# Windowed token attention, sigmoid attention and a top-2 expert feed-forward layer

A Trainium2 kernel in raw Bass, and a series of changes to it. Each change is traced through the code, then its result is given.

The kernel handles 8 batches as 4 pairs: PE transposes tokens into PSUM, projects them and scores 9-wide windows, while DVE, ACT and Pool form the softmax bands and a normalisation into `xn_all`. A second stage takes one batch at a time: the sync engine stages `xn_all` into two `xs` slots, PE forms keys, queries, scores and values, ACT applies the sigmoid, and DVE forms the low halves of the split operands and the residuals. A last stage routes each token to two of 16 experts and walks 12 chunks of 496 columns. PSUM banks and buffers are handed between engines by counting semaphores, and DVE orders most of its own dependent steps through `dve_step`.

## The inputs

The reference program's inputs, by name, type and shape:

~~~text
x: float32 [8, 750, 64]
L0_tok_W_qry: float32 [64, 64]
L0_tok_W_key: float32 [64, 64]
L0_tok_v: float32 [64]
L0_tok_b: float32 [64]
L0_attn_q_weight: float32 [64, 64]
L0_ffn_gate_w: float32 [64, 16]
L0_ffn_gate_b: float32 [16]
L0_ffn_w1: float32 [16, 64, 128]
L0_ffn_w2: float32 [16, 64, 128]
L0_ffn_w3: float32 [16, 128, 64]
~~~

## The kernel

This version passes the check below. Parts that the changes do not touch are left out, as marked.

~~~python
from contextlib import ExitStack
import concourse.bass as bass
from concourse import mybir
F32 = mybir.dt.float32
F32R = mybir.dt.float32r
ALU = mybir.AluOpType
ACT = mybir.ActivationFunctionType
AX = mybir.AxisListType
NB, L, C = 8, 750, 64
WIN = 9
NW = L - WIN + 1
TW, NT = 108, 7
TL = NW - (NT - 1) * TW
KW = TW + WIN - 1
NPAIR = NB // 2
NWP = NT * TW
HALF = NW // 2
NQ = 372
BK = 4 * TW
SEG = 84
QW = 764
KXW = SEG * WIN
E, HID = 16, 128
TOK = NB * NW
CH, NCH = 496, 12
TOKP = CH * NCH
C_HALF = 4
YT = CH // 4
GB = NB // 2
NPE = E // 2
BIG = 3.0e38
AHEAD, DMA_AHEAD = 1, 16
def tile_n(t):
    return TW if t < NT - 1 else TL
def build(nc, x, wq_tok, wk_tok, v_tok, b_tok, q_weight, gate_w, gate_b, w1, w2, w3, out):
# ... lines 36 to 109 left out
    d_t = at("d_t", [NT * E, NB, TW])
    assert place[0] <= t_end
    place[0] = a_base
    sil = [at(f"sil{k}", [HID, CH]) for k in range(2)]
# ... lines 114 to 119 left out
    fin = at("fin", [YT, 4, C])
    assert place[0] <= tail_base
    h2_d = nc.dram_tensor("h2_d", [TOKP, C], F32).ap()
    dt_d = nc.dram_tensor("dt_d", [E, TOKP], F32).ap()
    ps = ctx.enter_context(nc.psum_tensor("ps", [128, 8, 512], F32))
    def sem(name):
        return ctx.enter_context(nc.semaphore(name))
    tok_loaded, w_loaded, pool_const, dve_const, act_const = (
        sem(n) for n in ("tok_loaded", "w_loaded", "pool_const", "dve_const", "act_const"))
    sums_read = sem("sums_read")
    w_split = sem("w_split")
    x_loaded = [sem(f"x_loaded{p}") for p in range(NPAIR)]
    xt_ps, xt_sb, q_ps, q_sb, k_ps, k_sb = (sem(n) for n in ("xt_ps", "xt_sb", "q_ps", "q_sb", "k_ps", "k_sb"))
    sum_done, tanh_done, sc_ps, sc_sb, sct_ps, wt_copied = (
        sem(n) for n in ("sum_done", "tanh_done", "sc_ps", "sc_sb", "sct_ps", "wt_copied"))
    shifted, exp_done, wt_ready, band_ready, bt_ps = (
        sem(n) for n in ("shifted", "exp_done", "wt_ready", "band_ready", "bt_ps"))
    bt_sb, h_ps, h_sb = (sem(n) for n in ("bt_sb", "h_ps", "h_sb"))
    mean_ready, sq_ready, var_ready, rstd_ready, xn_ready = (
        sem(n) for n in ("mean_ready", "sq_ready", "var_ready", "rstd_ready", "xn_ready"))
    xs_loaded, kt_ps, khi_sb, klo_sb, qq_ps, qhi_sb, qlo_sb = (
        sem(n) for n in ("xs_loaded", "kt_ps", "khi_sb", "klo_sb", "qq_ps", "qhi_sb", "qlo_sb"))
    s_ps, sig_done, av_done, o_sb, ot_ps, h2_ready, h2_stored = (
        sem(n) for n in ("s_ps", "sig_done", "av_done", "o_sb", "ot_ps", "h2_ready", "h2_stored"))
    mean2, sq2, var2, rstd2, xn2_ready, x2t_ps, x2hi_sb, x2_ready, x3_stored = (
        sem(n) for n in ("mean2", "sq2", "var2", "rstd2", "xn2_ready", "x2t_ps", "x2hi_sb", "x2_ready", "x3_stored"))
    gate_ps, gate_sb, b_init, routed, rw_ready, disp_ready, dt_ps, dt_sb, dt_stored = (
        sem(n) for n in ("gate_ps", "gate_sb", "b_init", "routed", "rw_ready", "disp_ready", "dt_ps", "dt_sb",
                         "dt_stored"))
    pad_stored = sem("pad_stored")
    h_ready, sil_done, prod_done, out_done, scale_done, add_done, y_done, fin_done = (
        sem(n) for n in ("h_ready", "sil_done", "prod_done", "out_done", "scale_done", "add_done", "y_done",
                         "fin_done"))
    db_loaded = [sem(f"db_loaded{k}") for k in range(4)]
    h2_loaded, out_stored = sem("h2_loaded"), sem("out_stored")
    dve_step, pool_step = sem("dve_step"), sem("pool_step")
    out_rows = out.rearrange("b n c -> (b n) c")
    N_TOK_LOADS, N_W_LOADS = 2 * 2 + 2, 2 * 5 + 2
    block = ctx.enter_context(nc.Block())
    @block.sync
    def _(sp):
# ... lines 161 to 167 left out
        def load(dst, src):
            sp.dma_start(dst, src).then_inc(w_loaded, 16)
        for half in halves:
            load(qw_f[half, 0:C], q_weight)
            load(qw_f[half, C:128], q_weight)
            load(gw_f[half, :], gate_w)
            for w, dst in ((w1, w_f[0]), (w2, w_f[1])):
                load(dst[half, :].rearrange("d (e h) -> d e h", h=HID), w.rearrange("e d h -> d e h"))
        load(gb_row[:], gate_b.rearrange("(a e) -> a e", a=1).broadcast_to([TW, E]))
        load(w3_s[:], w3.rearrange("e h o -> h e o"))
        def stage_in(b, par):
            sp.wait_ge(xs_loaded, b * 32)
            for k in range(2):
                sp.dma_start(xs[par][:, :, k, :], xn_all[:, bass.ds(b, 1), :, :].rearrange("p a t c -> p (a t) c")
                             ).then_inc(xs_loaded, 16)
        def store_h2(b):
            sp.wait_ge(h2_ready, b + 1)
            rows = h2_d[bass.ds(b * NW, (NT - 1) * TW), :].rearrange("(t p) c -> p t c", p=TW)
            sp.dma_start(rows, h2_s[:, 0:NT - 1, :]).then_inc(h2_stored, 16)
            sp.dma_start(h2_d[bass.ds(b * NW + (NT - 1) * TW, TL), :], h2_s[0:TL, NT - 1, :]).then_inc(h2_stored, 16)
        def store_x3(b):
            sp.wait_ge(x2_ready, b + 1)
            sp.dma_start(x3[:, bass.ds(b * NW, NW)].bitcast(F32), x2_s[:, 0:NW].bitcast(F32)).then_inc(x3_stored, 16)
        def step(b, par, more, tail, lag):
            if lag:
                store_x3(b - 2)
            if tail:
                store_h2(b - 1)
            if more:
                sp.wait_ge(av_done, (b + 1) * NT)
                stage_in(b + 2, par)
        sp.wait_ge(sums_read, 1)
        sp.wait_ge(xn_ready, 1)
        sp.wait_ge(xt_sb, NPAIR)
        sp.wait_ge(k_ps, NPAIR)
        stage_in(0, 0)
        stage_in(1, 1)
        sp.wait_ge(xn_ready, NPAIR)
        sp.wait_ge(b_init, 1)
        sp.dma_start(h2_d[TOK:TOKP, :], zrow[0:TOKP - TOK, :]).then_inc(pad_stored, 16)
        sp.dma_start(dt_d[:, TOK:TOKP], zrow[:, 0:TOKP - TOK]).then_inc(pad_stored, 16)
        step(0, 0, True, False, False)
        step(1, 1, True, True, False)
        with sp.Fori(0, 2) as i:
            step(i * 2 + 2, 0, True, True, True)
            step(i * 2 + 3, 1, True, True, True)
        step(6, 0, False, True, True)
        step(7, 1, False, True, True)
        def store_dt(g):
            sp.wait_ge(dt_sb, g + 1)
            for b in range(g * GB, (g + 1) * GB):
                rows = bass.AP(dt_d.tensor, dt_d.offset + b * NW, [[TW, NT - 1], [TOKP, E], [1, TW]])
                sp.dma_start(rows, d_t[0:(NT - 1) * E, b, :]).then_inc(dt_stored, 16)
                sp.dma_start(dt_d[:, b * NW + (NT - 1) * TW:(b + 1) * NW],
                             d_t[(NT - 1) * E:NT * E, b, 0:TL]).then_inc(dt_stored, 16)
        def load_db(c, p):
            src = dt_d[2 * p:2 * p + 2, bass.ds(c * CH, CH)].unsqueeze(1).broadcast_to([2, C, CH])
            sp.dma_start(db[p % 4][:], src).then_inc(db_loaded[p % 4], 16)
        def load_h2(c):
            rows = h2_d[bass.ds(c * CH, CH), :].rearrange("(j p) c -> p j c", p=YT)
            sp.dma_start(h2_c[:, :, :], rows).then_inc(h2_loaded, 16)
# ... lines 229 to 270 left out
    def _(pool):
# ... lines 272 to 292 left out
        nc.gpsimd.affine_select(out=band[:], in_=band[:], compare_op=ALU.is_ge, fill=0.0, base=WIN - 1,
                                pattern=[[-1, 13 * WIN]], channel_multiplier=1).then_inc(pool_const, 1)
        def norm_a(p):
            h = h_all[:, bass.ds(p * 2, 2), :, :].rearrange("q b t c -> q (b t) c")
            pool.wait_ge(mean_ready, p + 1)
            nc.gpsimd.tensor_tensor(ln_c[:], h, ln_s[:, 0, :].unsqueeze(2).broadcast_to([TW, 2 * NT, C]),
                                    ALU.subtract).then_inc(pool_step, 1)
            pool.wait_ge(pool_step, p + 1)
            nc.gpsimd.tensor_tensor(ln_sq[:], ln_c[:], ln_c[:], ALU.mult).then_inc(sq_ready, 1)
        def bands(p):
            pool.wait_ge(wt_ready, p + 1)
            if p:
                pool.wait_ge(bt_ps, p * 4)
            m = band[:].rearrange("q (u r) -> q u r", r=WIN).unsqueeze(1).broadcast_to([TW, NT, 13, WIN])
            for b in range(2):
                f = wt[:, b, :, :].unsqueeze(2).broadcast_to([TW, NT, 13, WIN])
                nc.gpsimd.tensor_tensor(band_a[:, b * NT:(b + 1) * NT, :].rearrange("q n (u r) -> q n u r", r=WIN),
                                        f, m, ALU.mult).then_inc(band_ready, 1)
        def rstd_a(p):
            pool.wait_ge(var_ready, p + 1)
            nc.gpsimd.tensor_tensor(ln_s[:, 3, :], ln_s[:, 2, :], neg_half[:], ALU.pow).then_inc(rstd_ready, 1)
        for p in range(NPAIR):
            bands(p)
            if p > 1:
                rstd_a(p - 2)
            if p > 0:
                norm_a(p - 1)
        rstd_a(NPAIR - 2)
        norm_a(NPAIR - 1)
        rstd_a(NPAIR - 1)
        def centre(b):
            pool.wait_ge(mean2, b + 1)
            nc.gpsimd.tensor_tensor(bn_c[:], h2_s[:], bn_s[:, 0, :].unsqueeze(2).broadcast_to([TW, NT, C]),
                                    ALU.subtract).then_inc(pool_step, 1)
            pool.wait_ge(pool_step, b + NPAIR + 1)
            nc.gpsimd.tensor_tensor(bn_sq[:], bn_c[:], bn_c[:], ALU.mult).then_inc(sq2, 1)
        def normed(b):
            pool.wait_ge(var2, b + 1)
            nc.gpsimd.tensor_tensor(bn_s[:, 3, :], bn_s[:, 2, :], neg_half[:, 0:NT], ALU.pow).then_inc(rstd2, 1)
# ... lines 332 to 339 left out
        def chunk(c, first):
            for p in range(1, NPE):
                pool.wait_ge(scale_done, c * NPE + p + 1)
                pool.wait_ge(add_done, c * 7 + p - 1)
                if p < NPE - 1:
                    nc.gpsimd.tensor_tensor(acc[:], acc[:], res[p % 2][:], ALU.add).then_inc(add_done, 1)
                else:
                    if not first:
                        pool.wait_ge(y_done, c)
                    nc.gpsimd.tensor_tensor(acc_f[:], acc[:], res[p % 2][:], ALU.add).then_inc(add_done, 1)
# ... lines 350 to 357 left out
    def _(act):
        def twice(v):
            return v.rearrange("(a p b) -> a p b", a=1, b=1).broadcast_to([2, C, 1])
        halves = (slice(0, C), slice(C, 128))
        act.dma_start(b_col[:], twice(b_tok)).then_inc(tok_loaded, 16)
        act.dma_start(v_col[:], twice(v_tok)).then_inc(tok_loaded, 16)
        act.wait_ge(pool_const, 2)
        for half in halves:
            act.dma_start(wq_bd[half, half], wq_tok).then_inc(tok_loaded, 16)
            act.dma_start(wk_bd[half, half], wk_tok).then_inc(tok_loaded, 16)
        def tokens_out(p):
            act.wait_ge(xt_ps, p + 1)
            if p >= 2:
                act.wait_ge(k_ps, p - 1)
            bank = 6 * (p % 2)
            act.copy(x_t[:, p % 2, 0:BK], ps[:, bank, 0:BK])
            act.copy(x_t[:, p % 2, BK:L], ps[:, bank + 1, 0:L - BK]).then_inc(xt_sb, 1)
        def projected(p):
            act.wait_ge(q_ps, p + 1)
            if p == 0:
                act.wait_ge(tok_loaded, N_TOK_LOADS * 16)
            nc.scalar.activation(qb[:, p, 8:8 + NW].rearrange("q (h n) -> q h n", h=2), ps[:, 2:4, 0:HALF],
                                 ACT.Identity, bias=b_col[:]).then_inc(q_sb, 1)
            act.wait_ge(k_ps, p + 1)
            act.copy(kx[:, p, 0:L].rearrange("q (h n) -> q h n", h=2), ps[:, 4:6, 0:L // 2]).then_inc(k_sb, 1)
        def exps(p):
            act.wait_ge(shifted, p + 1)
            nc.scalar.activation(wt[:], wt[:], ACT.Exp).then_inc(exp_done, 1)
        def tanhs(p, i):
            act.wait_ge(sum_done, p * 3 + i + 1)
            v = th[:, p % 2, :].rearrange("q (r n) -> q r n", n=QW)[:, 3 * i:3 * i + 3, 8:8 + NW]
            nc.scalar.activation(v, v, ACT.Tanh).then_inc(tanh_done, 1)
        def scores_out(p):
            act.wait_ge(sc_ps, p + 1)
            if p:
                act.wait_ge(sct_ps, p)
            act.copy(sc_s[:, 0:NW].rearrange("q (h n) -> q h n", h=2), ps[0:96, 0:2, 0:HALF]).then_inc(sc_sb, 1)
        def bands_out(p):
            for b in range(2):
                for k in range(2):
                    n = 4 - k
                    act.wait_ge(bt_ps, p * 4 + 2 * b + k + 1)
                    last = act.copy(band_t[:, 7 * b + 4 * k:7 * b + 4 * k + n, :].rearrange("q t n -> q (t n)"),
                                    ps[0:KW, 4 + 2 * b + k, 0:n * TW])
            last.then_inc(bt_sb, 1)
        def sums_out(p):
            act.wait_ge(h_ps, p + 1)
            act.copy(h_all[:, 2 * p:2 * p + 2, :, :].rearrange("q b t c -> q b (t c)"),
                     ps[0:TW, 4:6, 0:NT * C]).then_inc(h_sb, 1)
        tokens_out(0)
        tokens_out(1)
        projected(0)
        tokens_out(2)
        projected(1)
        tanhs(0, 0)
        tokens_out(3)
        projected(2)
        tanhs(0, 1)
        projected(3)
        tanhs(0, 2)
        for p in range(NPAIR):
            more = p + 1 < NPAIR
            if p > 0:
                exps(p - 1)
            if more:
                tanhs(p + 1, 0)
            if p > 1:
                sums_out(p - 2)
            if more:
                tanhs(p + 1, 1)
            scores_out(p)
            if p > 0:
                bands_out(p - 1)
            if more:
                tanhs(p + 1, 2)
            if p == 1:
                act.wait_ge(w_loaded, N_W_LOADS * 16)
                act.copy(qw_r[:], qw_f[:]).then_inc(act_const, 1)
                act.copy(gw_r[:, 0, :], gw_f[:]).then_inc(act_const, 1)
                for k in range(2):
                    act.copy(w_hi[k][:].rearrange("d e h -> d (e h)"), w_f[k][:]).then_inc(act_const, 1)
        exps(NPAIR - 1)
        sums_out(NPAIR - 2)
        def key_hi(b, par, bank=4):
            act.wait_ge(kt_ps, b + 1)
            act.copy(k_hi[par][:, 0:BK], ps[:, bank, 0:BK])
            act.copy(k_hi[par][:, BK:NW], ps[:, bank + 1, 0:NW - BK]).then_inc(khi_sb, 1)
        def query_hi(b, par, bank=4):
            act.wait_ge(qq_ps, b + 1)
            act.copy(q_s[par][:].rearrange("q (h n) -> q h n", h=2), ps[:, bank:bank + 2, 0:NQ]).then_inc(qhi_sb, 1)
        def sigmoid(b, par, j, tail):
            n = (par + j) % 2
            act.wait_ge(s_ps, b * NT + j + 1)
            if j >= 2 or tail:
                act.wait_ge(av_done, b * NT + j - 1)
            nc.scalar.activation(att[n][0:tile_n(j)], ps[0:tile_n(j), 2 * n:2 * n + 2, 0:NQ],
                                 ACT.Sigmoid).then_inc(sig_done, 1)
        def x2_hi(b, bank=4):
            act.wait_ge(x2t_ps, b + 1 + AHEAD)
            act.wait_ge(x3_stored, b * 16 + DMA_AHEAD)
            act.wait_ge(gate_ps, b + AHEAD)
            act.copy(x2_s[:, 0:BK], ps[:, bank, 0:BK])
            act.copy(x2_s[:, BK:NW], ps[:, bank + 1, 0:NW - BK]).then_inc(x2hi_sb, 1)
        def dispatch_weights(g):
            act.wait_ge(routed, g + 1)
            nc.scalar.activation(r_w[:, 0, :], r_m[:, 2, :], ACT.Sigmoid, scale=-1.0)
            nc.scalar.activation(r_w[:, 1, :], r_m[:, 2, :], ACT.Sigmoid).then_inc(rw_ready, 1)
        def dispatch_out(g, bank):
            act.wait_ge(dt_ps, g + 1)
            act.copy(d_t[:, g * GB:(g + 1) * GB, :].rearrange("q b n -> q (b n)"), ps[0:NT * E, bank, 0:BK]
                     ).then_inc(dt_sb, 1)
        def step(b, par, prep, tail, lag):
            sigmoid(b, par, 0, tail)
            sigmoid(b, par, 1, tail)
            if lag:
                x2_hi(b - 2)
            sigmoid(b, par, 2, tail)
            sigmoid(b, par, 3, tail)
            if prep:
                key_hi(b + 1, 1 - par)
            else:
                dispatch_weights(0)
            sigmoid(b, par, 4, tail)
            sigmoid(b, par, 5, tail)
            if prep:
                query_hi(b + 1, 1 - par)
            sigmoid(b, par, 6, tail)
            if not prep:
                dispatch_out(0, 4)
# ... lines 487 to 498 left out
        def silu(c, e, first):
            act.wait_ge(h_ready, c * E + e + 1)
            if not (first and e < 2):
                act.wait_ge(prod_done, c * E + e - 1)
            nc.scalar.activation(sil[e % 2][:], ps[:, e % 2, 0:CH], ACT.Silu).then_inc(sil_done, 1)
# ... lines 504 to 518 left out
        with act.Fori(3, NCH) as c:
            for e in range(E):
                silu(c, e, False)
    @block.tensor
    def _(pe):
        pe.wait_ge(pool_const, 11)
        def tokens_t(p):
            pe.wait_ge(x_loaded[p], 64)
            if p >= 2:
                pe.wait_ge(xt_sb, p - 1)
            for t in range(NT):
                n = TW if t < NT - 1 else L - t * TW
                bank, o = divmod(t, 4)
                last = nc.tensor.transpose(ps[:, 6 * (p % 2) + bank, o * TW:o * TW + n],
                                           xk[0:n, p, t, :, :].rearrange("q b c -> q (b c)"), ident[0:n, 0:n])
            last.then_inc(xt_ps, 1)
        def project_in(p):
            if p == 0:
                pe.wait_ge(tok_loaded, N_TOK_LOADS * 16)
            pe.wait_ge(xt_sb, p + 1)
            if p >= 1:
                pe.wait_ge(q_sb, p)
            for h in range(2):
                last = nc.tensor.matmul(ps[:, 2 + h, 0:HALF], wq_bd[:],
                                        x_t[:, p % 2, 4 + h * HALF:4 + (h + 1) * HALF], start=True, stop=True)
            last.then_inc(q_ps, 1)
            if p >= 1:
                pe.wait_ge(k_sb, p)
            for h in range(2):
                last = nc.tensor.matmul(ps[:, 4 + h, 0:L // 2], wk_bd[:],
                                        x_t[:, p % 2, h * (L // 2):(h + 1) * (L // 2)], start=True, stop=True)
            last.then_inc(k_ps, 1)
        tokens_t(0)
        for p in range(NPAIR):
            if p + 1 < NPAIR:
                tokens_t(p + 1)
            project_in(p)
        pe.wait_ge(q_sb, NPAIR)
        pe.wait_ge(k_sb, NPAIR)
        def token_scores(p, i):
            pe.wait_ge(tanh_done, p * 3 + i + 1)
            if i == 0 and p:
                pe.wait_ge(sc_sb, p)
            src = th[:, p % 2, :].rearrange("q (r n) -> q r n", n=QW)
            for h in range(2):
                for g in range(3):
                    last = nc.tensor.matmul(
                        ps[32 * g:32 * g + 32, h, 0:HALF], v_sel[:, i, :],
                        src[:, 3 * i + g, 8 + h * HALF:8 + (h + 1) * HALF], start=(i == 0), stop=(i == 2))
            if i == 2:
                last.then_inc(sc_ps, 1)
        def scores_t(p):
            pe.wait_ge(sc_sb, p + 1)
            if p:
                pe.wait_ge(wt_copied, p)
            for t in range(NT):
                bank, o = divmod(t, 4)
                last = nc.tensor.transpose(ps[0:TW, 2 + bank, o * 96:o * 96 + 96], sc_s[:, t * TW:(t + 1) * TW],
                                           ident[0:96, 0:96])
            last.then_inc(sct_ps, 1)
        def bands_t(p):
            if p:
                pe.wait_ge(h_sb, p)
            for b in range(2):
                pe.wait_ge(band_ready, 2 * p + b + 1)
                for k in range(2):
                    for t in range(4 * k, min(4 * k + 4, NT)):
                        o = t % 4
                        last = nc.tensor.transpose(ps[0:KW, 4 + 2 * b + k, o * TW:(o + 1) * TW],
                                                   band_a[:, b * NT + t, 0:KW], ident[0:TW, 0:TW])
                    last.then_inc(bt_ps, 1)
        def window_sums(p):
            pe.wait_ge(bt_sb, p + 1)
            for b in range(2):
                for t in range(NT):
                    k = tile_n(t) + WIN - 1
                    last = nc.tensor.matmul(ps[0:TW, 4 + b, t * C:(t + 1) * C], band_t[0:k, b * NT + t, :],
                                            xk[0:k, p, t, b, :], start=True, stop=True)
            last.then_inc(h_ps, 1)
        pe.wait_ge(dve_const, 3)
        for p in range(NPAIR):
            token_scores(p, 0)
            if p > 0:
                scores_t(p - 1)
            token_scores(p, 1)
            if p > 1:
                window_sums(p - 2)
            token_scores(p, 2)
            if p > 0:
                bands_t(p - 1)
        scores_t(NPAIR - 1)
        window_sums(NPAIR - 2)
        def key_t(b, par, lag=False, first=4):
            if lag:
                pe.wait_ge(x2_ready, b - 2)
            pe.wait_ge(xs_loaded, (b + 1) * 32)
            for t in range(NT):
                n = tile_n(t)
                bank, o = divmod(t, 4)
                last = nc.tensor.transpose(ps[:, first + bank, o * TW:o * TW + n],
                                           xs[par][0:n, t, :, :].rearrange("q k c -> q (k c)"), ident[0:n, 0:n])
            last.then_inc(kt_ps, 1)
        def query(b, par, first=4):
            pe.wait_ge(klo_sb, b + 1)
            for h in range(2):
                cols = slice(h * NQ, (h + 1) * NQ)
                nc.tensor.matmul(ps[:, first + h, 0:NQ], qw_r[:], k_hi[par][:, cols], start=True, stop=False)
                last = nc.tensor.matmul(ps[:, first + h, 0:NQ], qw_r[:], k_lo[par][:, cols], start=False, stop=True)
            last.then_inc(qq_ps, 1)
# ... lines 628 to 638 left out
        def values(b, par, j):
# ... lines 640 to 647 left out
            last.then_inc(av_done, 1)
        def back_waits(b, lag):
            if lag:
                pe.wait_ge(gate_sb, b - 1 + AHEAD)
            pe.wait_ge(o_sb, b + 1)
        def back(b):
            for t in range(NT):
                last = nc.tensor.transpose(ps[0:TW, 7, t * C:(t + 1) * C], o_t[:, t * TW:(t + 1) * TW],
                                           ident[0:C, 0:C])
            last.then_inc(ot_ps, 1)
        def norm_t(b, first=4):
# ... lines 659 to 667 left out
            last.then_inc(x2t_ps, 1)
        def gates(b, lag=False):
            if lag:
                pe.wait_ge(h2_ready, b + 2)
# ... lines 672 to 676 left out
        def dispatch_t(g, bank):
            pe.wait_ge(disp_ready, g + 1)
            for b in range(GB):
                last = nc.tensor.transpose(ps[0:NT * E, bank, b * TW:(b + 1) * TW],
                                           logit[:, g * GB + b, :, :].rearrange("q t e -> q (t e)"),
                                           ident[0:TW, 0:TW])
            last.then_inc(dt_ps, 1)
        def step(b, par, prep, tail, lag):
            scores(b, par, 0)
            scores(b, par, 1)
            if lag:
                norm_t(b - 2)
            values(b, par, 0)
            if tail:
                back_waits(b - 1, lag)
            scores(b, par, 2)
            if tail:
                back(b - 1)
            values(b, par, 1)
            scores(b, par, 3)
            if prep:
                key_t(b + 1, 1 - par, lag)
            values(b, par, 2)
            scores(b, par, 4)
            values(b, par, 3)
            scores(b, par, 5)
            if prep:
                query(b + 1, 1 - par)
            values(b, par, 4)
            scores(b, par, 6)
            if lag:
                gates(b - 2, True)
            values(b, par, 5)
            if not prep:
                pe.wait_ge(x2_ready, NB - 2)
                dispatch_t(0, 4)
            values(b, par, 6)
        key_t(0, 0, first=0)
        bands_t(NPAIR - 1)
        pe.wait_ge(act_const, 4)
        pe.wait_ge(dve_const, 4)
        query(0, 0, 0)
        window_sums(NPAIR - 1)
        pe.wait_ge(h_sb, NPAIR)
        step(0, 0, True, False, False)
        step(1, 1, True, True, False)
# ... lines 723 to 726 left out
        step(7, 1, False, True, True)
        pe.wait_ge(w_split, 1)
        def expert(c, e, first):
            k = e % 2
# ... lines 731 to 746 left out
        def collect(c):
            pe.wait_ge(add_done, c * 7 + 7)
            pe.wait_ge(fin_done, c + AHEAD)
            for j in range(4):
                last = nc.tensor.matmul(ps[0:YT, 6, j * C:(j + 1) * C], acc_f[:, j * YT:(j + 1) * YT], stack2[:],
                                        start=True, stop=True)
            last.then_inc(y_done, 1)
# ... lines 754 to 791 left out
    def _(dve):
        steps = [0]
        class Chain:
            def __init__(self, base):
                self.base, self.n = base, 0
            def link(self, ins):
                self.n += 1
                ins.then_inc(dve_step, 1)
                dve.wait_ge(dve_step, self.base + self.n)
        tt, ts = nc.vector.tensor_tensor, nc.vector.tensor_scalar
        nc.vector.memset(qb[:, :, 0:8], 0.0)
        nc.vector.memset(qb[:, :, 8 + NW:QW], 0.0)
        nc.vector.memset(kx[:, :, L:KXW], 0.0)
        nc.vector.memset(sc_s[:, NW:NWP], 0.0)
        nc.vector.memset(v_sel[:], 0.0).then_inc(dve_const, 1)
        for e in range(E):
            last = nc.vector.memset(rank[:, e:e + 1], float(E - e))
        last.then_inc(dve_const, 1)
        dve.wait_ge(dve_const, 2)
        dve.wait_ge(tok_loaded, N_TOK_LOADS * 16)
        for k in range(2):
            for i in range(3):
                last = nc.vector.tensor_copy(v_sel[k * C:(k + 1) * C, i, 3 * k + i:3 * k + i + 1],
                                             v_col[k * C:(k + 1) * C, :])
        last.then_inc(dve_const, 1)
        def sums(p, i):
            if i == 0:
                dve.wait_ge(q_sb, p + 1)
                dve.wait_ge(k_sb, p + 1)
            for g in range(3):
                r, o = 3 * g + i, (3 * i + g) * QW
                dst = th[:, p % 2, o + r:o + r + KXW].rearrange("q (s w) -> q s w", w=WIN)
                q = qb[:, p, r:r + KXW].rearrange("q (s w) -> q s w", w=WIN)
                k = kx[:, p, :].rearrange("q (s w) -> q s w", w=WIN)[:, :, r:r + 1]
                last = tt(dst, q, k.broadcast_to([128, SEG, WIN]), ALU.add)
            last.then_inc(sum_done, 1)
        def softmax_top(p):
            dve.wait_ge(sct_ps, p + 1)
            if p:
                dve.wait_ge(band_ready, 2 * p)
            for b in range(2):
                for k in range(2):
                    n = 4 - k
                    src = ps[0:TW, 2 + k, 0:n * 96].rearrange("q (t g i) -> q t g i", t=n, g=3)
                    last = nc.vector.tensor_copy(
                        wt[:, b, 4 * k:4 * k + n, :].rearrange("q t (g i) -> q t g i", g=3),
                        src[:, :, :, 3 * b:3 * b + 3])
            last.then_inc(wt_copied, 1)
            dve.wait_ge(wt_copied, p + 1)
            chain.link(nc.vector.tensor_reduce(wt_max[:], wt_rows, AX.X, ALU.max))
            tt(wt_rows, wt_rows, wt_max[:].unsqueeze(2).broadcast_to([TW, 2 * NT, WIN]), ALU.subtract
               ).then_inc(shifted, 1)
        def softmax_end(p):
            dve.wait_ge(exp_done, p + 1)
            chain.link(nc.vector.tensor_reduce(wt_sum[:], wt_rows, AX.X, ALU.add))
            chain.link(nc.vector.reciprocal(wt_sum[:], wt_sum[:]))
            tt(wt_rows, wt_rows, wt_sum[:].unsqueeze(2).broadcast_to([TW, 2 * NT, WIN]), ALU.mult
               ).then_inc(wt_ready, 1)
        def mean_a(p):
            dve.wait_ge(h_sb, p + 1)
            h = h_all[:, 2 * p:2 * p + 2, :, :].rearrange("q b t c -> q (b t) c")
            chain.link(nc.vector.tensor_reduce(ln_s[:, 1, :], h, AX.X, ALU.add))
            ts(ln_s[:, 0, :], ln_s[:, 1, :], 1.0 / C, None, ALU.mult).then_inc(mean_ready, 1)
        def var_a(p):
            dve.wait_ge(sq_ready, p + 1)
            chain.link(nc.vector.tensor_reduce(ln_s[:, 1, :], ln_sq[:], AX.X, ALU.add))
            ts(ln_s[:, 2, :], ln_s[:, 1, :], 1.0 / C, 1e-5, ALU.mult, ALU.add).then_inc(var_ready, 1)
        def normed_a(p):
            dve.wait_ge(rstd_ready, p + 1)
            tt(xn_all[:, 2 * p:2 * p + 2, :, :].rearrange("q b t c -> q (b t) c"), ln_c[:],
               ln_s[:, 3, :].unsqueeze(2).broadcast_to([TW, 2 * NT, C]), ALU.mult).then_inc(xn_ready, 1)
        wt_rows = wt[:].rearrange("q b t r -> q (b t) r")
        chain = Chain(0)
        for i in range(3):
            sums(0, i)
        for p in range(NPAIR):
            more = p + 1 < NPAIR
            if p > 0:
                softmax_top(p - 1)
                softmax_end(p - 1)
            if more and p > 0:
                dve.wait_ge(sc_ps, p)
            if more:
                sums(p + 1, 0)
            if p > 2:
                var_a(p - 3)
            if more:
                sums(p + 1, 1)
            if p > 2:
                normed_a(p - 3)
            if p > 1:
                mean_a(p - 2)
            if more:
                sums(p + 1, 2)
            if p == NPAIR - 2:
                dve.wait_ge(act_const, 4)
                tt(qw_r[C:128, :], qw_f[C:128, :], qw_r[C:128, :].bitcast(F32), ALU.subtract)
                tt(gw_r[:, 1, :], gw_f[:], gw_r[:, 0, :].bitcast(F32), ALU.subtract).then_inc(dve_const, 1)
                dve.wait_ge(sum_done, NPAIR * 3)
                for par in range(2):
                    nc.vector.memset(k_hi[par][:, NW:NWP].bitcast(F32), 0.0)
                    last = nc.vector.memset(k_lo[par][:, NW:NWP].bitcast(F32), 0.0)
                last.then_inc(sums_read, 1)
        softmax_top(NPAIR - 1)
        softmax_end(NPAIR - 1)
        var_a(NPAIR - 3)
        normed_a(NPAIR - 3)
        mean_a(NPAIR - 2)
        def pads():
            nc.vector.memset(x2_s[:, NW:NWP].bitcast(F32), 0.0)
            nc.vector.memset(x3[:, TOK:TOKP].bitcast(F32), 0.0)
            nc.vector.memset(zrow[:], 0.0)
            nc.vector.memset(o_t[:, NW:NWP], 0.0).then_inc(b_init, 1)
        def key_lo(b, par, bank=4):
            dve.wait_ge(khi_sb, b + 1)
            tt(k_lo[par][:, 0:BK], ps[:, bank, 0:BK], k_hi[par][:, 0:BK].bitcast(F32), ALU.subtract)
            tt(k_lo[par][:, BK:NW], ps[:, bank + 1, 0:NW - BK], k_hi[par][:, BK:NW].bitcast(F32), ALU.subtract
               ).then_inc(klo_sb, 1)
        def query_lo(b, par, bank=4):
            dve.wait_ge(qhi_sb, b + 1)
            low = q_s[par][C:128, :].rearrange("q (h n) -> q h n", h=2)
            tt(low, ps[C:128, bank:bank + 2, 0:NQ], low.bitcast(F32), ALU.subtract).then_inc(qlo_sb, 1)
        def attended(b):
            dve.wait_ge(av_done, (b + 1) * NT)
            dve.wait_ge(ot_ps, b + AHEAD)
            nc.vector.tensor_copy(o_t[:, 0:NQ], ps[0:C, 6, 0:NQ])
            nc.vector.tensor_copy(o_t[:, NQ:NW], ps[C:128, 6, 0:NW - NQ]).then_inc(o_sb, 1)
        def residual(b, chain):
            dve.wait_ge(ot_ps, b + 1 + AHEAD)
            dve.wait_ge(h2_stored, b * 32 + DMA_AHEAD)
            tt(h2_s[:], ps[0:TW, 7, 0:NT * C].rearrange("q (t c) -> q t c", c=C),
               h_all[:, bass.ds(b, 1), :, :].rearrange("q a t c -> q (a t) c"), ALU.add).then_inc(h2_ready, 1)
            dve.wait_ge(h2_ready, b + 1)
            chain.link(nc.vector.tensor_reduce(bn_s[:, 1, :], h2_s[:], AX.X, ALU.add))
            ts(bn_s[:, 0, :], bn_s[:, 1, :], 1.0 / C, None, ALU.mult).then_inc(mean2, 1)
        def variance(b, chain):
            dve.wait_ge(sq2, b + 1)
            chain.link(nc.vector.tensor_reduce(bn_s[:, 1, :], bn_sq[:], AX.X, ALU.add))
            ts(bn_s[:, 2, :], bn_s[:, 1, :], 1.0 / C, 1e-5, ALU.mult, ALU.add).then_inc(var2, 1)
        def x2_lo(b, bank=4):
            dve.wait_ge(x2hi_sb, b + 1)
            tt(x2_s[C:128, 0:BK], ps[C:128, bank, 0:BK], x2_s[C:128, 0:BK].bitcast(F32), ALU.subtract)
            tt(x2_s[C:128, BK:NW], ps[C:128, bank + 1, 0:NW - BK], x2_s[C:128, BK:NW].bitcast(F32), ALU.subtract
               ).then_inc(x2_ready, 1)
        def logits(b, chain):
            lg = logit[:, bass.ds(b, 1), :, :].rearrange("q a t e -> q (a t) e")
            dve.wait_ge(gate_ps, b + 1 + AHEAD)
            parts = ps[0:TW, 7, 0:NT * 2 * E].rearrange("q (t k e) -> q k t e", k=2, e=E)
            chain.link(tt(lg, parts[:, 0], gb_row[:].unsqueeze(1).broadcast_to([TW, NT, E]), ALU.add))
            tt(lg, parts[:, 1], lg, ALU.add).then_inc(gate_sb, 1)
        def route(g, part, chain):
            over = lambda v: v.unsqueeze(2).broadcast_to([TW, GB * NT, E])
            lg = logit[:, g * GB:(g + 1) * GB, :, :].rearrange("q b t e -> q (b t) e")
            rk = rank[:].unsqueeze(1).broadcast_to([TW, GB * NT, E])
            if part == 0:
                chain.link(nc.vector.tensor_reduce(r_m[:, 0, :], lg, AX.X, ALU.max))
                chain.link(tt(lg, lg, over(r_m[:, 0, :]), ALU.subtract))
                chain.link(nc.vector.scalar_tensor_tensor(r_b[:], lg, 0.0, rk, ALU.is_equal, ALU.mult))
            elif part == 1:
                chain.link(nc.vector.tensor_reduce(r_m[:, 1, :], r_b[:], AX.X, ALU.max))
                chain.link(tt(r_b[:], r_b[:], over(r_m[:, 1, :]), ALU.is_equal))
                chain.link(nc.vector.scalar_tensor_tensor(r_a[:], r_b[:], -BIG, lg, ALU.mult, ALU.add))
            elif part == 2:
                chain.link(nc.vector.tensor_reduce(r_m[:, 2, :], r_a[:], AX.X, ALU.max))
                chain.link(tt(r_a[:], r_a[:], over(r_m[:, 2, :]), ALU.is_equal))
                chain.link(tt(r_a[:], r_a[:], rk, ALU.mult))
            else:
                chain.link(nc.vector.tensor_reduce(r_m[:, 3, :], r_a[:], AX.X, ALU.max))
                tt(r_a[:], r_a[:], over(r_m[:, 3, :]), ALU.is_equal).then_inc(routed, 1)
        def dispatch(g, chain):
            dve.wait_ge(rw_ready, g + 1)
            dve.wait_ge(routed, g + 1)
            over = lambda v: v.unsqueeze(2).broadcast_to([TW, GB * NT, E])
            tt(r_b[:], r_b[:], over(r_w[:, 0, :]), ALU.mult)
            chain.link(tt(r_a[:], r_a[:], over(r_w[:, 1, :]), ALU.mult))
            tt(logit[:, g * GB:(g + 1) * GB, :, :].rearrange("q b t e -> q (b t) e"), r_b[:], r_a[:], ALU.add
               ).then_inc(disp_ready, 1)
        TAIL_LINKS, B_LINKS = 2, 3
        b_first = NPAIR * 5
        def step(b, par, prep, tail, lag, chain=None):
            if chain is None:
                chain = Chain(b_first if not lag else (b - 2) * B_LINKS + b_first + TAIL_LINKS)
                routing = False
            else:
                routing = True
            if tail:
                attended(b - 1)
            if routing and not prep:
                route(0, 3, chain)
            if lag:
                x2_lo(b - 2)
            if tail:
                residual(b - 1, chain)
            if routing and prep:
                dve.wait_ge(gate_sb, GB + AHEAD)
                route(0, 0, chain)
            if prep:
                key_lo(b + 1, 1 - par)
            if tail:
                variance(b - 1, chain)
            if routing and prep:
                route(0, 1, chain)
            if routing and not prep:
                dispatch(0, chain)
            if prep:
                query_lo(b + 1, 1 - par)
            if lag:
                logits(b - 2, chain)
            if routing and prep:
                route(0, 2, chain)
        key_lo(0, 0, 0)
        query_lo(0, 0, 0)
        var_a(NPAIR - 2)
        normed_a(NPAIR - 2)
        mean_a(NPAIR - 1)
        pads()
        key_lo(1, 1)
        var_a(NPAIR - 1)
        query_lo(1, 1)
        normed_a(NPAIR - 1)
        for k in range(2):
            last = tt(w_lo[k][:].rearrange("d e h -> d (e h)"), w_f[k][:],
                      w_hi[k][:].rearrange("d e h -> d (e h)").bitcast(F32), ALU.subtract)
        last.then_inc(w_split, 1)
        assert chain.n == b_first
        step(1, 1, True, True, False)
        with dve.Fori(0, 2) as i:
            step(i * 2 + 2, 0, True, True, True)
            step(i * 2 + 3, 1, True, True, True)
        chain = Chain(b_first + TAIL_LINKS + 4 * B_LINKS)
        step(6, 0, True, True, True, chain)
        step(7, 1, False, True, True, chain)
        attended(NB - 1)
        def product(c, e, first):
            dve.wait_ge(sil_done, c * E + e + 1)
            if not (first and e < 4):
                dve.wait_ge(out_done, c * NPE + e // 2 - 1)
            tt(prod[e % 4][:], sil[e % 2][:], ps[:, 2 + e % 2, 0:CH], ALU.mult).then_inc(prod_done, 1)
        def scale(c, p, first):
            dve.wait_ge(out_done, c * NPE + p + 1)
            dve.wait_ge(db_loaded[p % 4], (c * 2 + p // 4 + 1) * 16)
            if p >= 3:
                dve.wait_ge(add_done, c * 7 + p - 2)
            elif not first:
                dve.wait_ge(add_done, c * 7)
            dst = acc if p == 0 else res[p % 2]
            tt(dst[:], ps[:, 4 + p % 2, 0:CH], db[p % 4][:], ALU.mult).then_inc(scale_done, 1)
        def finish(c, first):
            dve.wait_ge(y_done, c + 1)
            dve.wait_ge(h2_loaded, (c + 1) * 16)
            if not first:
                dve.wait_ge(out_stored, c * 16 + DMA_AHEAD)
            tt(fin[:], ps[0:YT, 6, 0:4 * C].rearrange("q (j c) -> q j c", c=C), h2_c[:], ALU.add
               ).then_inc(fin_done, 1)
# ... lines 1046 to 1079 left out
_INS = ["x", "L0_tok_W_qry", "L0_tok_W_key", "L0_tok_v", "L0_tok_b", "L0_attn_q_weight", "L0_ffn_gate_w",
        "L0_ffn_gate_b", "L0_ffn_w1", "L0_ffn_w2", "L0_ffn_w3"]
def kernel(**inputs):
# ... lines 1083 to 1088 left out
    for name in _INS:
        a = _np.ascontiguousarray(inputs[name])
        arrays[f"in_{name}"] = a
        args.append(nc.dram_tensor(f"in_{name}", a.shape, _mybir.dt.from_np(a.dtype), kind="ExternalInput").ap())
    out = nc.dram_tensor("out_0", (NB, NW, C), _mybir.dt.float32, kind="ExternalOutput").ap()
# ... lines 1094 to 1097 left out
~~~

## The check

Each version is built for the chip and then run in the instruction-level simulator with its race detector on. The run must end, and the outputs must be finite and agree with the reference within bounds. A version can fail by a data race (a PSUM bank conflict among them), a semaphore race, a deadlock, NaN or inf, wrong values, a read of memory that it has not written, or a refusal by the build. The simulator fills memory that was never written with NaN and refuses most reads of bytes that still belong to an earlier tile.

## Change 1, to the kernel above

~~~diff
--- before.py
+++ after.py
@@ -314,12 +314,11 @@
         for p in range(NPAIR):
             bands(p)
             if p > 1:
+                norm_a(p - 2)
                 rstd_a(p - 2)
-            if p > 0:
-                norm_a(p - 1)
-        rstd_a(NPAIR - 2)
-        norm_a(NPAIR - 1)
-        rstd_a(NPAIR - 1)
+        for p in range(NPAIR - 2, NPAIR):
+            norm_a(p)
+            rstd_a(p)
         def centre(b):
             pool.wait_ge(mean2, b + 1)
             nc.gpsimd.tensor_tensor(bn_c[:], h2_s[:], bn_s[:, 0, :].unsqueeze(2).broadcast_to([TW, NT, C]),
@@ -419,6 +418,9 @@
             more = p + 1 < NPAIR
             if p > 0:
                 exps(p - 1)
+            if not more:
+                for k in range(2):
+                    act.copy(w_hi[k][:].rearrange("d e h -> d (e h)"), w_f[k][:]).then_inc(act_const, 1)
             if more:
                 tanhs(p + 1, 0)
             if p > 1:
@@ -434,8 +436,6 @@
                 act.wait_ge(w_loaded, N_W_LOADS * 16)
                 act.copy(qw_r[:], qw_f[:]).then_inc(act_const, 1)
                 act.copy(gw_r[:, 0, :], gw_f[:]).then_inc(act_const, 1)
-                for k in range(2):
-                    act.copy(w_hi[k][:].rearrange("d e h -> d (e h)"), w_f[k][:]).then_inc(act_const, 1)
         exps(NPAIR - 1)
         sums_out(NPAIR - 2)
         def key_hi(b, par, bank=4):
@@ -549,7 +549,9 @@
                                         x_t[:, p % 2, h * (L // 2):(h + 1) * (L // 2)], start=True, stop=True)
             last.then_inc(k_ps, 1)
         tokens_t(0)
-        for p in range(NPAIR):
+        project_in(0)
+        tokens_t(1)
+        for p in range(1, NPAIR):
             if p + 1 < NPAIR:
                 tokens_t(p + 1)
             project_in(p)
@@ -598,15 +600,13 @@
         pe.wait_ge(dve_const, 3)
         for p in range(NPAIR):
             token_scores(p, 0)
-            if p > 0:
-                scores_t(p - 1)
             token_scores(p, 1)
             if p > 1:
                 window_sums(p - 2)
             token_scores(p, 2)
             if p > 0:
                 bands_t(p - 1)
-        scores_t(NPAIR - 1)
+            scores_t(p)
         window_sums(NPAIR - 2)
         def key_t(b, par, lag=False, first=4):
             if lag:
@@ -807,6 +807,10 @@
         for e in range(E):
             last = nc.vector.memset(rank[:, e:e + 1], float(E - e))
         last.then_inc(dve_const, 1)
+        for p in range(2):
+            dve.wait_ge(xt_ps, p + 1)
+            nc.vector.tensor_copy(x_t[:, p, 0:BK], ps[:, 6 * p, 0:BK])
+            nc.vector.tensor_copy(x_t[:, p, BK:L], ps[:, 6 * p + 1, 0:L - BK]).then_inc(xt_sb, 1)
         dve.wait_ge(dve_const, 2)
         dve.wait_ge(tok_loaded, N_TOK_LOADS * 16)
         for k in range(2):
@@ -866,13 +870,13 @@
             sums(0, i)
         for p in range(NPAIR):
             more = p + 1 < NPAIR
-            if p > 0:
-                softmax_top(p - 1)
-                softmax_end(p - 1)
             if more and p > 0:
                 dve.wait_ge(sc_ps, p)
             if more:
                 sums(p + 1, 0)
+            if p > 0:
+                softmax_top(p - 1)
+                softmax_end(p - 1)
             if p > 2:
                 var_a(p - 3)
             if more:
@@ -884,7 +888,7 @@
             if more:
                 sums(p + 1, 2)
             if p == NPAIR - 2:
-                dve.wait_ge(act_const, 4)
+                dve.wait_ge(act_const, 2)
                 tt(qw_r[C:128, :], qw_f[C:128, :], qw_r[C:128, :].bitcast(F32), ALU.subtract)
                 tt(gw_r[:, 1, :], gw_f[:], gw_r[:, 0, :].bitcast(F32), ALU.subtract).then_inc(dve_const, 1)
                 dve.wait_ge(sum_done, NPAIR * 3)
@@ -894,9 +898,6 @@
                 last.then_inc(sums_read, 1)
         softmax_top(NPAIR - 1)
         softmax_end(NPAIR - 1)
-        var_a(NPAIR - 3)
-        normed_a(NPAIR - 3)
-        mean_a(NPAIR - 2)
         def pads():
             nc.vector.memset(x2_s[:, NW:NWP].bitcast(F32), 0.0)
             nc.vector.memset(x3[:, TOK:TOKP].bitcast(F32), 0.0)
@@ -970,7 +971,7 @@
         b_first = NPAIR * 5
         def step(b, par, prep, tail, lag, chain=None):
             if chain is None:
-                chain = Chain(b_first if not lag else (b - 2) * B_LINKS + b_first + TAIL_LINKS)
+                chain = Chain((b - 2) * B_LINKS + b_first + TAIL_LINKS)
                 routing = False
             else:
                 routing = True
@@ -999,22 +1000,33 @@
                 logits(b - 2, chain)
             if routing and prep:
                 route(0, 2, chain)
+        def w_low(k):
+            return tt(w_lo[k][:].rearrange("d e h -> d (e h)"), w_f[k][:],
+                      w_hi[k][:].rearrange("d e h -> d (e h)").bitcast(F32), ALU.subtract)
+        dve.wait_ge(act_const, 4)
         key_lo(0, 0, 0)
         query_lo(0, 0, 0)
+        var_a(NPAIR - 3)
+        w_low(0)
+        normed_a(NPAIR - 3)
+        mean_a(NPAIR - 2)
+        dve.wait_ge(h_sb, NPAIR)
+        pads()
+        w_low(1).then_inc(w_split, 1)
+        key_lo(1, 1)
         var_a(NPAIR - 2)
+        query_lo(1, 1)
         normed_a(NPAIR - 2)
         mean_a(NPAIR - 1)
-        pads()
-        key_lo(1, 1)
+        attended(0)
         var_a(NPAIR - 1)
-        query_lo(1, 1)
+        assert chain.n == b_first
+        chain = Chain(b_first)
+        residual(0, chain)
+        key_lo(2, 0)
         normed_a(NPAIR - 1)
-        for k in range(2):
-            last = tt(w_lo[k][:].rearrange("d e h -> d (e h)"), w_f[k][:],
-                      w_hi[k][:].rearrange("d e h -> d (e h)").bitcast(F32), ALU.subtract)
-        last.then_inc(w_split, 1)
-        assert chain.n == b_first
-        step(1, 1, True, True, False)
+        query_lo(2, 0)
+        variance(0, chain)
         with dve.Fori(0, 2) as i:
             step(i * 2 + 2, 0, True, True, True)
             step(i * 2 + 3, 1, True, True, True)
~~~

The change moves the w_hi copies, Pool normalisation, PE transposes and DVE tail to new positions, and adds DVE copies of x_t for pairs 0 and 1 that increment xt_sb. Two things are to be checked: whether each x_t slot has one ordered writer per pair and xt_sb counts those copies exactly, and whether stage_in(2) can issue before key_lo(2, 0) without needing the later normed_a(NPAIR - 1).

`tokens_out(0)` still runs on ACT. It waits only for `act.wait_ge(xt_ps, p + 1)`, which is 1, because its `k_ps` wait is guarded by `p >= 2`. It reads `ps[:, bank, 0:BK]` with bank 0 into slot 0 of `x_t`. The added DVE loop also waits for `xt_ps` 1, reads `ps[:, 6 * p, 0:BK]`, again bank 0, and writes the same slot. Neither engine waits for the other. The Trainium skill's PSUM page says that two engines on one bank and quadrant collide, reads included, so this is a data race. `xt_sb` also receives 2 + 4 = 6 increments for 4 pairs.

`stage_in(2)` stands in `step(0, 0, True, False, False)`, behind `sp.wait_ge(xn_ready, NPAIR)`. `key_lo(2, 0)` needs `khi_sb` 3, which needs `kt_ps` 3, which needs `xs_loaded` 96, the third `stage_in`. The fourth `xn_ready` comes from `normed_a(NPAIR - 1)`, which DVE issues after `key_lo(2, 0)`. That circle is a second fault, a deadlock. The bank clash is met first, straight after the first transposes.

Verdict: it fails with a data race.

Result: the version failed with a data race.

~~~text
PsumBankConflict: PSUM bank conflict (core 0): Activation READ(ps) and the earlier DVE READ(ps) both use PSUM bank 0, partitions 0-31, and nothing orders them: the earlier instruction is DVE instruction #22 and engine Activation is only synchronized with DVE instructions through #0. Two engines may not access one 2048-byte PSUM bank within the same 32-partition quadrant at the same time, reads included and whether or not their bytes overlap (here partitions 0-127 on DVE and 0-127 on Activation): the bank is one single-ported RAM per partition and the hardware does not arbitrate. On trn2 the NEFF runs to completion and NRT reports TRAINIUM_NC_ERROR_TYPE_PSUM_COLLISION (NRT_EXEC_COMPLETED_WITH_ERR, code 1004), a colliding read can return corrupted data and a colliding Activation or DVE write is mostly dropped; measured for every pairing of a PE write, an Activation read or write and a DVE read or write in one block, clean across quadrants and across banks. Order the two with a semaphore wait, or put them on different banks. (neuron-cc's scheduler fences such pairs, in a pass concourse does not run; Tile serializes the accesses to each PSUM bank.)
[cut]
~~~

## Change 2, to the kernel above

~~~diff
--- before.py
+++ after.py
@@ -128,6 +128,7 @@
         sem(n) for n in ("tok_loaded", "w_loaded", "pool_const", "dve_const", "act_const"))
     sums_read = sem("sums_read")
     w_split = sem("w_split")
+    xt_first = sem("xt_first")
     x_loaded = [sem(f"x_loaded{p}") for p in range(NPAIR)]
     xt_ps, xt_sb, q_ps, q_sb, k_ps, k_sb = (sem(n) for n in ("xt_ps", "xt_sb", "q_ps", "q_sb", "k_ps", "k_sb"))
     sum_done, tanh_done, sc_ps, sc_sb, sct_ps, wt_copied = (
@@ -198,7 +199,6 @@
                 stage_in(b + 2, par)
         sp.wait_ge(sums_read, 1)
         sp.wait_ge(xn_ready, 1)
-        sp.wait_ge(xt_sb, NPAIR)
         sp.wait_ge(k_ps, NPAIR)
         stage_in(0, 0)
         stage_in(1, 1)
~~~

The change declares a semaphore xt_first that nothing yet uses, and removes the sync engine's wait for xt_sb to reach NPAIR before stage_in(0, 0). Two things are to be checked: whether k_ps at NPAIR implies that every tokens_out copy counted by xt_sb has ended, and whether declaring xt_first without any increment or wait leaves the build and the other semaphores unaffected.

`project_in(3)` executes `pe.wait_ge(xt_sb, p + 1)`, which is 4, ahead of its matmuls, and its last matmul with `wk_bd` carries `last.then_inc(k_ps, 1)`. `k_ps` gains one per pair, 4 in all. The Trainium skill's TensorE page says that matmuls start and complete in program order, so the fourth increment comes from pair 3. `sp.wait_ge(k_ps, NPAIR)` therefore passes only after PE has seen `xt_sb` at 4. Those 4 increments are the ones on the closing copies of `tokens_out(0)` to `tokens_out(3)`, exactly what the removed line counted. The same wait also covers the matmul reads of `x_t`.

`xt_first` is bound by one more `sem` call, which enters one `nc.semaphore`. The printed declarations rise from 85 to 86, against the 256 hardware semaphores on the core, of which some are reserved. No `then_inc` and no `wait_ge` names it. Every other semaphore keeps its own handle, and increments and waits refer to handles, so every printed count meets its threshold unchanged.

Verdict: it passes the check.

Result: the version passed the check.

## Change 3, to the kernel above

~~~diff
--- before.py
+++ after.py
@@ -202,12 +202,13 @@
         sp.wait_ge(k_ps, NPAIR)
         stage_in(0, 0)
         stage_in(1, 1)
-        sp.wait_ge(xn_ready, NPAIR)
         sp.wait_ge(b_init, 1)
         sp.dma_start(h2_d[TOK:TOKP, :], zrow[0:TOKP - TOK, :]).then_inc(pad_stored, 16)
         sp.dma_start(dt_d[:, TOK:TOKP], zrow[:, 0:TOKP - TOK]).then_inc(pad_stored, 16)
+        sp.wait_ge(xn_ready, 2)
         step(0, 0, True, False, False)
         step(1, 1, True, True, False)
+        sp.wait_ge(xn_ready, NPAIR)
         with sp.Fori(0, 2) as i:
             step(i * 2 + 2, 0, True, True, True)
             step(i * 2 + 3, 1, True, True, True)
~~~

The change lets the sync engine issue the zrow stores after b_init without first waiting for xn_ready at NPAIR, run step(0) and step(1) once xn_ready reaches 2, and wait for NPAIR only before its loop. Two things are to be checked: whether xn_ready at 2 covers every part of xn_all that stage_in(2) and stage_in(3) read, and whether the zrow stores need no ordering beyond b_init.

`normed_a(p)` writes `xn_all[:, 2 * p:2 * p + 2, :, :]` and adds 1 to `xn_ready`, and DVE issues it for p = 0, 1, 2, 3. A count of 2 means batches 0 to 3 are written. `stage_in` reads `xn_all[:, bass.ds(b, 1), :, :]`: `step(0, ...)` stages batch 2 and `step(1, ...)` batch 3, both inside pair 1. Batch 4 is first staged inside `sp.Fori(0, 2)`, behind the `NPAIR` wait. That wait can pass, because DVE issues `normed_a(NPAIR - 1)` ahead of its own `step(1, 1, True, True, False)`.

`zrow` has one printed writer, `nc.vector.memset(zrow[:], 0.0)` in `pads()`. It stands ahead of the `o_t` memset that carries `.then_inc(b_init, 1)`, and the Trainium skill's PSUM page gives VectorE a strict FIFO queue. `normed_a`, the source of `xn_ready`, writes only `xn_all`. The stores fill positions 5936 to 5951 of `h2_d` and `dt_d`; `store_h2` and `store_dt` end at 8 * 742 = 5936, so nothing overlaps.

Verdict: it passes the check.

Result: the version passed the check.

## Change 4, on top of change 2

~~~diff
--- before.py
+++ after.py
@@ -202,12 +202,13 @@
         sp.wait_ge(k_ps, NPAIR)
         stage_in(0, 0)
         stage_in(1, 1)
-        sp.wait_ge(xn_ready, NPAIR)
         sp.wait_ge(b_init, 1)
         sp.dma_start(h2_d[TOK:TOKP, :], zrow[0:TOKP - TOK, :]).then_inc(pad_stored, 16)
         sp.dma_start(dt_d[:, TOK:TOKP], zrow[:, 0:TOKP - TOK]).then_inc(pad_stored, 16)
+        sp.wait_ge(xn_ready, 2)
         step(0, 0, True, False, False)
         step(1, 1, True, True, False)
+        sp.wait_ge(xn_ready, NPAIR)
         with sp.Fori(0, 2) as i:
             step(i * 2 + 2, 0, True, True, True)
             step(i * 2 + 3, 1, True, True, True)
@@ -314,12 +315,11 @@
         for p in range(NPAIR):
             bands(p)
             if p > 1:
+                norm_a(p - 2)
                 rstd_a(p - 2)
-            if p > 0:
-                norm_a(p - 1)
-        rstd_a(NPAIR - 2)
-        norm_a(NPAIR - 1)
-        rstd_a(NPAIR - 1)
+        for p in range(NPAIR - 2, NPAIR):
+            norm_a(p)
+            rstd_a(p)
         def centre(b):
             pool.wait_ge(mean2, b + 1)
             nc.gpsimd.tensor_tensor(bn_c[:], h2_s[:], bn_s[:, 0, :].unsqueeze(2).broadcast_to([TW, NT, C]),
@@ -367,8 +367,7 @@
             act.dma_start(wk_bd[half, half], wk_tok).then_inc(tok_loaded, 16)
         def tokens_out(p):
             act.wait_ge(xt_ps, p + 1)
-            if p >= 2:
-                act.wait_ge(k_ps, p - 1)
+            act.wait_ge(k_ps, p - 1)
             bank = 6 * (p % 2)
             act.copy(x_t[:, p % 2, 0:BK], ps[:, bank, 0:BK])
             act.copy(x_t[:, p % 2, BK:L], ps[:, bank + 1, 0:L - BK]).then_inc(xt_sb, 1)
@@ -404,8 +403,6 @@
             act.wait_ge(h_ps, p + 1)
             act.copy(h_all[:, 2 * p:2 * p + 2, :, :].rearrange("q b t c -> q b (t c)"),
                      ps[0:TW, 4:6, 0:NT * C]).then_inc(h_sb, 1)
-        tokens_out(0)
-        tokens_out(1)
         projected(0)
         tokens_out(2)
         projected(1)
@@ -419,6 +416,9 @@
             more = p + 1 < NPAIR
             if p > 0:
                 exps(p - 1)
+            if not more:
+                for k in range(2):
+                    act.copy(w_hi[k][:].rearrange("d e h -> d (e h)"), w_f[k][:]).then_inc(act_const, 1)
             if more:
                 tanhs(p + 1, 0)
             if p > 1:
@@ -434,8 +434,6 @@
                 act.wait_ge(w_loaded, N_W_LOADS * 16)
                 act.copy(qw_r[:], qw_f[:]).then_inc(act_const, 1)
                 act.copy(gw_r[:, 0, :], gw_f[:]).then_inc(act_const, 1)
-                for k in range(2):
-                    act.copy(w_hi[k][:].rearrange("d e h -> d (e h)"), w_f[k][:]).then_inc(act_const, 1)
         exps(NPAIR - 1)
         sums_out(NPAIR - 2)
         def key_hi(b, par, bank=4):
@@ -525,7 +523,7 @@
         def tokens_t(p):
             pe.wait_ge(x_loaded[p], 64)
             if p >= 2:
-                pe.wait_ge(xt_sb, p - 1)
+                pe.wait_ge(xt_first, p - 1)
             for t in range(NT):
                 n = TW if t < NT - 1 else L - t * TW
                 bank, o = divmod(t, 4)
@@ -535,7 +533,10 @@
         def project_in(p):
             if p == 0:
                 pe.wait_ge(tok_loaded, N_TOK_LOADS * 16)
-            pe.wait_ge(xt_sb, p + 1)
+            if p < 2:
+                pe.wait_ge(xt_first, p + 1)
+            else:
+                pe.wait_ge(xt_sb, p - 1)
             if p >= 1:
                 pe.wait_ge(q_sb, p)
             for h in range(2):
@@ -549,7 +550,9 @@
                                         x_t[:, p % 2, h * (L // 2):(h + 1) * (L // 2)], start=True, stop=True)
             last.then_inc(k_ps, 1)
         tokens_t(0)
-        for p in range(NPAIR):
+        project_in(0)
+        tokens_t(1)
+        for p in range(1, NPAIR):
             if p + 1 < NPAIR:
                 tokens_t(p + 1)
             project_in(p)
@@ -598,15 +601,13 @@
         pe.wait_ge(dve_const, 3)
         for p in range(NPAIR):
             token_scores(p, 0)
-            if p > 0:
-                scores_t(p - 1)
             token_scores(p, 1)
             if p > 1:
                 window_sums(p - 2)
             token_scores(p, 2)
             if p > 0:
                 bands_t(p - 1)
-        scores_t(NPAIR - 1)
+            scores_t(p)
         window_sums(NPAIR - 2)
         def key_t(b, par, lag=False, first=4):
             if lag:
@@ -807,6 +808,10 @@
         for e in range(E):
             last = nc.vector.memset(rank[:, e:e + 1], float(E - e))
         last.then_inc(dve_const, 1)
+        for p in range(2):
+            dve.wait_ge(xt_ps, p + 1)
+            nc.vector.tensor_copy(x_t[:, p, 0:BK], ps[:, 6 * p, 0:BK])
+            nc.vector.tensor_copy(x_t[:, p, BK:L], ps[:, 6 * p + 1, 0:L - BK]).then_inc(xt_first, 1)
         dve.wait_ge(dve_const, 2)
         dve.wait_ge(tok_loaded, N_TOK_LOADS * 16)
         for k in range(2):
@@ -866,13 +871,13 @@
             sums(0, i)
         for p in range(NPAIR):
             more = p + 1 < NPAIR
-            if p > 0:
-                softmax_top(p - 1)
-                softmax_end(p - 1)
             if more and p > 0:
                 dve.wait_ge(sc_ps, p)
             if more:
                 sums(p + 1, 0)
+            if p > 0:
+                softmax_top(p - 1)
+                softmax_end(p - 1)
             if p > 2:
                 var_a(p - 3)
             if more:
@@ -884,7 +889,7 @@
             if more:
                 sums(p + 1, 2)
             if p == NPAIR - 2:
-                dve.wait_ge(act_const, 4)
+                dve.wait_ge(act_const, 2)
                 tt(qw_r[C:128, :], qw_f[C:128, :], qw_r[C:128, :].bitcast(F32), ALU.subtract)
                 tt(gw_r[:, 1, :], gw_f[:], gw_r[:, 0, :].bitcast(F32), ALU.subtract).then_inc(dve_const, 1)
                 dve.wait_ge(sum_done, NPAIR * 3)
~~~

The change moves the first two x_t copies to DVE under xt_first, delays the w_hi copies, reorders Pool, PE and DVE work, and splits the sync engine's xn_ready wait. Two things are to be checked: whether the new xt_first, xt_sb and k_ps thresholds order every x_t copy against tokens_t and project_in, and whether both w_hi copies finish before the w_lo subtractions with DVE waiting for act_const 2.

DVE copies pairs 0 and 1 out of banks 0-1 and 6-7 and raises `xt_first` to 1 and 2. Of the `tokens_out` calls ACT now makes only `tokens_out(2)` and `tokens_out(3)`, raising `xt_sb` to 1 and 2. `tokens_t(2)` and `tokens_t(3)` wait for `xt_first` 1 and 2, so each bank is read out before PE overwrites it. `project_in` waits for `xt_first` 1 and 2, then `xt_sb` 1 and 2: one count per copy. ACT reuses slots 0 and 1 after `k_ps` 1 and 2, when `project_in(0)` and `project_in(1)` have finished reading them. Its `xt_ps` waits of 3 and 4 put it behind the DVE copies.

ACT raises `act_const` in the order `qw_r`, `gw_r`, then the two `w_hi` copies. DVE's wait for 2 covers the two operands it subtracts there. The `w_lo` subtractions follow `query_lo(0, 0, 0)`, which waits for `qhi_sb` 1. `query_hi` gives that after `qq_ps` 1, and PE issues `query(0, 0, 0)` after `pe.wait_ge(act_const, 4)`. Both `w_hi` copies have therefore ended.

Verdict: it passes the check.

Result: the version passed the check.

## Change 5, on top of change 4

~~~diff
--- before.py
+++ after.py
@@ -899,9 +899,6 @@
                 last.then_inc(sums_read, 1)
         softmax_top(NPAIR - 1)
         softmax_end(NPAIR - 1)
-        var_a(NPAIR - 3)
-        normed_a(NPAIR - 3)
-        mean_a(NPAIR - 2)
         def pads():
             nc.vector.memset(x2_s[:, NW:NWP].bitcast(F32), 0.0)
             nc.vector.memset(x3[:, TOK:TOKP].bitcast(F32), 0.0)
@@ -975,7 +972,7 @@
         b_first = NPAIR * 5
         def step(b, par, prep, tail, lag, chain=None):
             if chain is None:
-                chain = Chain(b_first if not lag else (b - 2) * B_LINKS + b_first + TAIL_LINKS)
+                chain = Chain((b - 2) * B_LINKS + b_first + TAIL_LINKS)
                 routing = False
             else:
                 routing = True
@@ -1004,22 +1001,33 @@
                 logits(b - 2, chain)
             if routing and prep:
                 route(0, 2, chain)
+        def w_low(k):
+            return tt(w_lo[k][:].rearrange("d e h -> d (e h)"), w_f[k][:],
+                      w_hi[k][:].rearrange("d e h -> d (e h)").bitcast(F32), ALU.subtract)
+        dve.wait_ge(act_const, 4)
         key_lo(0, 0, 0)
         query_lo(0, 0, 0)
+        var_a(NPAIR - 3)
+        w_low(0)
+        normed_a(NPAIR - 3)
+        mean_a(NPAIR - 2)
+        dve.wait_ge(h_sb, NPAIR)
+        pads()
+        w_low(1).then_inc(w_split, 1)
+        key_lo(1, 1)
         var_a(NPAIR - 2)
+        query_lo(1, 1)
         normed_a(NPAIR - 2)
         mean_a(NPAIR - 1)
-        pads()
-        key_lo(1, 1)
+        attended(0)
         var_a(NPAIR - 1)
-        query_lo(1, 1)
+        assert chain.n == b_first
+        chain = Chain(b_first)
+        residual(0, chain)
+        key_lo(2, 0)
         normed_a(NPAIR - 1)
-        for k in range(2):
-            last = tt(w_lo[k][:].rearrange("d e h -> d (e h)"), w_f[k][:],
-                      w_hi[k][:].rearrange("d e h -> d (e h)").bitcast(F32), ALU.subtract)
-        last.then_inc(w_split, 1)
-        assert chain.n == b_first
-        step(1, 1, True, True, False)
+        query_lo(2, 0)
+        variance(0, chain)
         with dve.Fori(0, 2) as i:
             step(i * 2 + 2, 0, True, True, True)
             step(i * 2 + 3, 1, True, True, True)
~~~

The change interleaves the remaining normalisation and w_lo work on DVE with the first attention batches, writing out step(1) so that normed_a(NPAIR - 1) follows key_lo(2, 0). Two things are to be checked: whether everything key_lo(2, 0) waits for can happen before xn_ready reaches NPAIR, and whether the dve_step bases of each Chain match the links issued before it.

`key_lo(2, 0)` waits for `khi_sb` 3, which follows `kt_ps` 3 from `key_t` of batch 2, which follows `xs_loaded` 96. The sync engine issues that `stage_in(2)` after `b_init` 1, `xn_ready` 2 and `av_done` 7. Ahead of `key_lo(2, 0)`, DVE has issued `pads()`, `normed_a` for pairs 0, 1 and 2, `query_lo(1, 1)` and `attended(0)`. `xn_ready` can thus reach 3 and `o_sb` 1, which PE's `back_waits` needs before that `key_t`. The sync engine asks for `xn_ready` at `NPAIR` only ahead of its loop, so no link of this path needs `normed_a(NPAIR - 1)`.

`Chain(0)` takes 3 softmax links, 1 in `mean_a` and 1 in `var_a` per pair: 4 * 5 = 20 by `var_a(NPAIR - 1)`, matching `b_first`. `Chain(b_first)` adds one in `residual(0, chain)` and one in `variance(0, chain)`, giving 22. The loop's bases are 22, 25, 28 and 31, each step adding 3 through `residual`, `variance` and `logits`. The last chain starts at 20 + 2 + 12 = 34, so every base equals the links before it.

Verdict: it passes the check.

Result: the version passed the check.
